# A change to a kernel

A Trainium2 kernel in raw Bass. Each change is traced through the code before it is run; then its result is given, and at the end why.

## The inputs

From the reference program:

~~~python
kernel_name = 'mk_seq_preln_d1_jaxref_r8_2adf8d'
~~~

The reference program's inputs, by name, type and shape:

~~~text
L0_attn_x: float32 [32, 256, 128]
L0_attn_w_in: float32 [384, 128]
L0_attn_b_in: float32 [384]
L0_attn_w_out: float32 [128, 128]
L0_attn_b_out: float32 [128]
L0_ffn_gate_w: float32 [16, 128]
L0_ffn_e_bias: float32 [16]
L0_ffn_gate_proj: float32 [16, 64, 128]
L0_ffn_up_proj: float32 [16, 64, 128]
L0_ffn_down_proj: float32 [16, 128, 64]
L0_ffn_shared_gate_w: float32 [64, 128]
L0_ffn_shared_up_w: float32 [64, 128]
L0_ffn_shared_down_w: float32 [128, 64]
~~~

## The kernel

This version passes the check below. Parts that the changes do not touch are left out, as marked.

~~~python
import math
import concourse.bass as bass
from concourse import mybir
from contextlib import ExitStack
FP32 = mybir.dt.float32
F32R = mybir.dt.float32r
BF16 = mybir.dt.bfloat16
FP16 = mybir.dt.float16
ALU = mybir.AluOpType
ACT = mybir.ActivationFunctionType
AX = mybir.AxisListType
EPS = 1e-5
MASKED = -1e30
MAX_UNIT = 1024.0
def build_block(nc, x, w_in, b_in, w_out, b_out, gate_w, e_bias, gate_proj, up_proj, down_proj,
                sh_gate, sh_up, sh_down, out):
    P = 128
    B, S, E = x.shape
    H, HD = 16, 8
    NE, I = gate_proj.shape[0], gate_proj.shape[1]
    TOK = 2 * S
    NT = TOK // P
    STEPS = B * S // TOK
# ... lines 24 to 38 left out
    for bank, blocks in enumerate(KEY_BANKS):
        at = 0
        for n in blocks:
            width = min(WIN, KB * (n + 1))
            KEYWIN[n] = (bank, at, KB * (n + 1) - width, width)
# ... lines 44 to 47 left out
    NCH = sum(CHUNKS)
    x_t = x.rearrange("b s e -> (b s) e").rearrange("(i t p) e -> i p t e", p=P, t=NT)
    out_t = out.rearrange("b s e -> (b s) e").rearrange("(i t p) e -> i p t e", p=P, t=NT)
    x1_d = nc.dram_tensor("x1_scratch", [STEPS, P, NT * E], FP32).ap()
    hl_d = nc.dram_tensor("qk_scratch", [2, 4, P, TOK], FP16).ap()
    wt_d = nc.dram_tensor("weight_scratch", [2, NE, TOK], FP32).ap()
    mx_d = nc.dram_tensor("max_scratch", [2, P, KB], FP16).ap()
    ctx = ExitStack()
    with ctx:
        def sb(name, shape, dt):
            return ctx.enter_context(nc.sbuf_tensor(name, shape, dt))
        def pb(name, shape, dt):
            return ctx.enter_context(nc.psum_tensor(name, shape, dt))
        def sem(name):
            return ctx.enter_context(nc.semaphore(name))
        ident = sb("ident", [P, P], FP32)
        repeat = sb("repeat", [P, P], BF16)
        edges = sb("edges", [P, 2, KB], BF16)
        headrow = sb("headrow", [P, C], FP32)
        repeat2 = sb("repeat2", [P, 2, TB], BF16)
        edges2 = sb("edges2", [P, 2, TB], BF16)
        eps = sb("eps", [P, NT], FP32)
        minus_half = sb("minus_half", [P, NT], FP32)
        wraw = sb("wraw", [P, 4, E], FP32)
        wT = sb("wT", [P, 4, P], FP32)
        bnat = sb("bnat", [P, 2], FP32)
        brow = sb("brow", [2, P], FP32)
        bqk = sb("bqk", [P, 2], FP32)
        bv = sb("bv", [P, 1], FP32)
        bvB = sb("bvB", [P, P], FP32)
        boB = sb("boB", [P, E], FP32)
        cvec = sb("cvec", [P, E], FP32)
        xin = [sb(f"xin{p}", [P, NT, E], FP32) for p in range(2)]
        stats = sb("stats", [P, NT, 6], FP32)
        meanvar = sb("meanvar", [P, NT, 2], FP32)
        veps = sb("veps", [P, NT], FP32)
        rstd = sb("rstd", [P, NT], FP32)
        xcent = sb("xcent", [P, NT, E], FP32)
        xhat = sb("xhat", [P, NT, E], FP32)
        xres = [sb(f"xres{p}", [P, NT, E], FP32) for p in range(2)]
        xT = sb("xT", [P, TOK], FP32)
        hl = sb("hl", [P, 2, 2, TOK], FP16)
        qdiag = sb("qdiag", [P, 2 * NB, C, KB], FP16)
        stacks = [sb(f"stacks{p}", [P, NE // 2 * TOK], FP32) for p in range(2)]
        qkstack = [t[:, 0:2 * G * TOK // 2].bitcast(FP16).rearrange("p (n g t) -> p n g t", n=2, g=G) for t in stacks]
        vdiag = [t[:, 2 * G * TOK // 2:NE // 2 * TOK].rearrange("p (n k) -> p n k", k=32) for t in stacks]
        spread = [t[:, :].rearrange("p (n t) -> p n t", t=TOK) for t in stacks]
        chunkmax = sb("chunkmax", [P, G, NCH], FP32)
        rowmax = sb("rowmax", [P, G, NB], FP32)
        rowmax16 = sb("rowmax16", [P, G * NB], FP16)
        rowmaxT = [sb(f"rowmaxT{b}", [P, KB], FP16) for b in range(2)]
        probs = [sb(f"probs{n}", [P, 512], FP32) for n in range(PAIRS)]
        tails = [sb(f"tails{n}", [P, 4 * TB], FP32) for n in range(2)]
        attT = sb("attT", [P, 2 * S], FP32)
        rden = sb("rden", [P, 2 * G * C], FP32)
        att = sb("att", [P, 2, P], FP32)
        attTn = sb("attTn", [P, 2 * P], FP32)
        x1 = [sb(f"x1_{p}", [P, NT, E], FP32) for p in range(2)]
        NP = NE // 2
        TOPK, SCALING = 4, 2.5
        CUT = -1.0
        DVE_OPS = 24
        UNIT = (1.0 + math.exp(-CUT)) / 2.0
        FILLER, TAKEN = -3e38, 3e38
        wgu_raw = sb("wgu_raw", [P, 2 * NP, E], FP32)
        wsh_raw = sb("wsh_raw", [P, E], FP32)
        wr_raw = sb("wr_raw", [NE, E], FP32)
        wd_raw = sb("wd_raw", [P, NE, I], FP32)
        wds_raw = sb("wds_raw", [P, I], FP32)
        bias = sb("bias", [P, NE], FP32)
        whigh = sb("whigh", [P, 2 * NP + 1, P], F32R)
        wlow = sb("wlow", [P, 2 * NP + 1, P], F32R)
        wrt = sb("wrt", [P, 2, NE], F32R)
        WHOLE = ()
        SPLIT = [p for p in range(NP) if p not in WHOLE]
        wd_high = sb("wd_high", [P, NP, E], F32R)
        wd_low = sb("wd_low", [P, NP, E], F32R)
        wd = sb("wd", [P, max(1, len(WHOLE)), E], FP32)
        product_high = [sb(f"product_high{n}", [P, TOK], F32R) for n in range(3)]
        product_low = [sb(f"product_low{n}", [P, TOK], F32R) for n in range(3)]
# ... lines 128 to 134 stand in the diff
        tanh_over = sb("tanh_over", [P, NT, NE], FP32)
        choice_copy = sb("choice_copy", [P, NT, NE], FP32)
        pair_sums = sb("pair_sums", [P, NT * 4, 6], FP32)
        group = sb("group", [P, NT, 4], FP32)
        later = sb("later", [P, 4, 4], FP32)
        at_least = sb("at_least", [P, NT, 4, 4], FP32)
        beats = sb("beats", [P, NT, 4, 4], FP32)
        wins = sb("wins", [P, NT, 4], FP32)
        masked0 = sb("masked0", [P, NT, NE + 8 - TOPK], FP32)
        needles = sb("needles", [P, NT, 8], FP32)
# ... lines 145 to 151 stand in the diff
        weightQ = [sb(f"weightQ{p}", [P, NE * NT], FP32) for p in range(2)]
        silu = [probs[n][:, :] for n in (0, 1)]
        weighted = [probs[n][:, :] for n in (2, 3)]
        inter = [probs[n][:, :] for n in (4, 5, 6)]
        assert (NP + 1) % 3 == 0
        yT = probs[7][:, :]
        result = [sb(f"result{p}", [P, NT, E], FP32) for p in range(2)]
        ps_max2 = pb("ps_max", [P, 2, 512], FP32)
        ps_max = [ps_max2[:, n, :] for n in range(2)]
        ps_sc2 = pb("ps_sc", [P, 2, 512], FP32)
        ps_sc = [ps_sc2[:, n, :] for n in range(2)]
        ps_att = pb("ps_att", [P, 512], FP32)
        ps_a = pb("ps_a", [P, 512], FP32)
        ps_b = pb("ps_b", [P, 512], FP32)
        ps_c = pb("ps_c", [P, 512], FP32)
        product = ps_b[:, :]
        ROUTE = NT * 2 * NE
        score = ps_a[:, 0:NT * NE].rearrange("p (t n) -> p t n", t=NT)
        choice = ps_a[:, NT * NE:2 * NT * NE].rearrange("p (t n) -> p t n", t=NT)
        silu_below = ps_a[:, ROUTE:ROUTE + NT * NE].rearrange("p (t n) -> p t n", t=NT)
# ... lines 172 to 177 stand in the diff
        brow_ready = sem("brow_ready")
        bqk_done = sem("bqk_done")
        bqk_ready = sem("bqk_ready")
        b_loaded = sem("b_loaded")
        bo_loaded = sem("bo_loaded")
        const_ready = sem("const_ready")
        ident_ready = sem("ident_ready")
        rows_ready = sem("rows_ready")
        consts_ready = sem("consts_ready")
        ffn_consts_ready = sem("ffn_consts_ready")
        cleared = sem("cleared")
        stacks_copied = sem("stacks_copied")
        rstd_ready = sem("rstd_ready")
        wt_done = sem("wt_done")
        wt_ready = sem("wt_ready")
        bv_ready = sem("bv_ready")
        cvec_done = sem("cvec_done")
        cvec_ready = sem("cvec_ready")
        buffers_ready = [sem(f"buffers_ready{p}") for p in range(2)]
        x_loaded = [sem(f"x_loaded{p}") for p in range(2)]
        pool_chain = sem("pool_chain")
        dve_chain = sem("dve_chain")
        stats_ready = sem("stats_ready")
        dve_passed = sem("dve_passed")
        sp_passed = sem("sp_passed")
        xhat_ready = sem("xhat_ready")
        xres_ready = sem("xres_ready")
        xtr_done = sem("xtr_done")
        xT_ready = sem("xT_ready")
        qk_done = sem("qk_done")
        high_ready = sem("high_ready")
        low_ready = sem("low_ready")
        qdiag_ready = sem("qdiag_ready")
        v_done = sem("v_done")
        vdiag_ready = sem("vdiag_ready")
        split_stored = [sem(f"split_stored{p}") for p in range(2)]
        consts2_ready = sem("consts2_ready")
        qk_loaded = [sem(f"qk_loaded{p}") for p in range(2)]
        max_full = sem("max_full")
        max_free = sem("max_free")
        rowmax_ready = sem("rowmax_ready")
        max_stored = [sem(f"max_stored{b}") for b in range(2)]
        max_loaded = [sem(f"max_loaded{b}") for b in range(2)]
        sc_full = sem("sc_full")
        probs_ready = sem("probs_ready")
        pv_done = sem("pv_done")
        attT_ready = sem("attT_ready")
        att_tr_done = sem("att_tr_done")
        att_ready = sem("att_ready")
        attn_tr_done = sem("attn_tr_done")
        attTn_ready = sem("attTn_ready")
        proj_done = sem("proj_done")
        x1_ready = sem("x1_ready")
        x1_stored = [sem(f"x1_stored{p}") for p in range(2)]
        rm_chain = sem("rm_chain")
        nd_chain = sem("nd_chain")
        ffn_loaded = sem("ffn_loaded")
        fw_done = sem("fw_done")
        fw_high = sem("fw_high")
        fw_low = sem("fw_low")
        xres_loaded = [sem(f"xres_loaded{p}") for p in range(2)]
        xh_ready = sem("xh_ready")
        xl_ready = sem("xl_ready")
        logit_done = sem("logit_done")
        clipped_ready = sem("clipped_ready")
        score_ready = sem("score_ready")
        score_done = sem("score_done")
        share_ready = sem("share_ready")
        weight_ready = sem("weight_ready")
        weightQ_ready = sem("weightQ_ready")
        weight_stored = [sem(f"weight_stored{p}") for p in range(2)]
        spread_loaded = [[sem(f"spread_loaded{p}_{half}") for half in range(2)] for p in range(2)]
        route_dve = sem("route_dve")
        g_done = sem("g_done")
        u_done = sem("u_done")
        silu_ready = sem("silu_ready")
        gated_ready = sem("gated_ready")
        down_done = sem("down_done")
        weighted_ready = sem("weighted_ready")
        product_high_ready = sem("product_high_ready")
# ... lines 258 to 263 left out
        WEIGHT_BANKS = [(("router",), NE), (("sh",), P)] + [(("gu", n), 4 * P) for n in range(0, 2 * NP, 4)]
# ... lines 265 to 295 left out
        def after(engine, semaphore, value):
            if value > 0:
                engine.wait_ge(semaphore, value)
# ... lines 299 to 439 left out
        def _(pool):
# ... lines 441 to 478 left out
            def residual(d):
                if not valid(d):
                    return
                after(pool, x1_ready, 2 * d - 2)
                pool.wait_ge(qdiag_ready, d + 1)
                pool.wait_ge(x_loaded[d % 2], 16 * (d // 2 + 1))
                nc.gpsimd.tensor_tensor(xres[d % 2][:, :, :], xin[d % 2][:, :, :],
                                        cvec[:, :].unsqueeze(1).to_broadcast([P, NT, E]), ALU.add
                                        ).then_inc(xres_ready, 1)
            inverse_deviation(0)
            pool.wait_ge(pool_chain, 2)
            pool.sem_inc(rstd_ready, 1)
            pool.sem_inc(pool_chain, 1)
            nc.gpsimd.memset(repeat[:, :], 0.0).then_inc(const_ready, 1)
            pool.wait_ge(const_ready, made())
            nc.gpsimd.memset(edges[:, :, :], 0.0).then_inc(const_ready, 1)
            pool.wait_ge(const_ready, made())
            for q in range(4):
                rows = slice(32 * q, 32 * q + 32)
                select(repeat[rows, :].rearrange("p (c k) -> p c k", c=C), ALU.not_equal, 0,
                       [[0, C], [-1, KB]], 1.0).then_inc(const_ready, 1)
                pool.wait_ge(const_ready, made())
                select(edges[rows, 0, :], ALU.is_ge, 0, [[1, KB]], MASKED, -1).then_inc(const_ready, 1)
                pool.wait_ge(const_ready, made())
                select(edges[rows, 1, :], ALU.is_ge, 0, [[-1, KB]], MASKED, 1).then_inc(const_ready, 1)
                pool.wait_ge(const_ready, made())
            pool.sem_inc(consts_ready, 1)
            pool.wait_ge(cvec_ready, 1)
            def other_constants():
                nc.gpsimd.memset(repeat2[:, :, :], 0.0).then_inc(const_ready, 1)
                pool.wait_ge(const_ready, made())
                nc.gpsimd.memset(edges2[:, :, :], 0.0).then_inc(const_ready, 1)
                pool.wait_ge(const_ready, made())
                for q in range(2):
                    rows = slice(TB * q, TB * q + TB)
                    select(repeat2[rows, :, :], ALU.not_equal, 0, [[0, 2], [-1, TB]], 1.0).then_inc(const_ready, 1)
                    pool.wait_ge(const_ready, made())
                    select(edges2[rows, 0, :], ALU.is_ge, 0, [[1, TB]], MASKED, -1).then_inc(const_ready, 1)
                    pool.wait_ge(const_ready, made())
                    select(edges2[rows, 1, :], ALU.is_ge, 0, [[-1, TB]], MASKED, 1).then_inc(const_ready, 1)
                    pool.wait_ge(const_ready, made())
                pool.sem_inc(consts2_ready, 1)
            def ffn_constants():
                nc.gpsimd.memset(masked0[:, :, :], FILLER).then_inc(const_ready, 1)
                pool.wait_ge(const_ready, made())
                nc.gpsimd.memset(needles[:, :, :], FILLER).then_inc(const_ready, 1)
                pool.wait_ge(const_ready, made())
                nc.gpsimd.memset(later[:, :, :], 1.0).then_inc(const_ready, 1)
                pool.wait_ge(const_ready, made())
                select(later[:, :, :], ALU.is_ge, -1, [[-1, 4], [1, 4]], 0.0, 0).then_inc(const_ready, 1)
                pool.wait_ge(const_ready, made())
                pool.sem_inc(ffn_consts_ready, 1)
            for i in range(STEPS):
                residual(i)
                if i == 0:
                    other_constants()
                layer_norm(i + 1)
                if i == 0:
                    ffn_constants()
            layer_norm(STEPS + 1)
            layer_norm(STEPS + 2)
            def scale_weight(d):
                if not valid(d):
                    return
                pool.wait_ge(share_ready, d + 1)
                after(pool, weightQ_ready, d)
                nc.gpsimd.tensor_tensor(weight[:, :, :].rearrange("p n t -> p t n"), chosen[:, :, :],
                                        share[:, :].unsqueeze(2).to_broadcast([P, NT, NE]), ALU.mult
                                        ).then_inc(weight_ready, 1)
            def weigh(d, p):
                n = (NP + 1) * d + p
                if p % (NP // 2) == 0:
                    pool.wait_ge(spread_loaded[d % 2][p // (NP // 2)], 32 * (d // 2 + 1))
                pool.wait_ge(silu_ready, n + 1)
                after(pool, gated_ready, n - 1 if p >= 2 else n - 2)
                nc.gpsimd.tensor_tensor(weighted[p % 2], silu[n % 2], spread[d % 2][:, p, :], ALU.mult
                                        ).then_inc(weighted_ready, 1)
            scale_weight(0)
            scale_weight(1)
            for d in range(STEPS):
# ... lines 559 to 571 stand in the diff
                if not valid(d):
                    return
                act.wait_ge(xtr_done, d + 1)
                after(act, qk_done, 2 * d)
                after(act, v_done, 4 * d)
                nc.scalar.copy(xT[:, :], ps_a[:, :]).then_inc(xT_ready, 1)
            def high_part(d, n):
                if not valid(d):
                    return
                after(act, split_stored[1 - d % 2], 32 * ((d + 1) // 2))
                if n == 1:
                    after(act, max_full, 8 * d)
                act.wait_ge(qk_done, 2 * d + n + 1)
                act.wait_ge(bqk_ready, 1)
                nc.scalar.activation(hl[:, 0, n, :], (ps_b, ps_c)[n][:, :], ACT.Identity, bias=bqk[:, n:n + 1]
                                     ).then_inc(high_ready, 1)
            def spread_v(d):
                if not valid(d):
                    return
                act.wait_ge(buffers_ready[d % 2], 1)
                act.wait_ge(v_done, 4 * d + 4)
                after(act, pv_done, 6 * (d - 1))
                src = ps_a[:, :].rearrange("p (t n e d) -> p t n e d", t=NT, n=PAIRS, e=2)
                for a in range(2):
                    for e in range(2):
                        dst = vdiag[d % 2][TB * e:TB * e + TB, :, 16 * e:16 * e + HD]
                        dst = dst.rearrange("p (t a n) d -> p t a n d", a=2, n=PAIRS)
                        last = nc.scalar.copy(dst[:, :, a], src[TB * a:TB * a + TB, :, :, e, :])
                last.then_inc(vdiag_ready, 1)
            def exps(d, u):
                if not valid(d):
                    return
                b, r = u // (C + 1), u % (C + 1)
                after(act, pv_done, 6 * d + 3 * b + (r // 2 - 2 if r < C else 0))
                for s in range(2):
                    act.wait_ge(sc_full, 2 * UNITS * d + 2 * u + s + 1)
                    dst = probs[2 * r + s] if r < C else tails[s]
                    nc.scalar.activation(dst[:, :], ps_sc[s][:, 0:dst.shape[1]], ACT.Exp, scale=SCALE
                                         ).then_inc(probs_ready, 1)
            def take_att(d, b):
                if not valid(d):
                    return
                act.wait_ge(pv_done, 6 * d + 3 * b + 3)
                after(act, att_tr_done, 2 * d + b)
                nc.scalar.copy(attT[:, :], ps_att[:, :]).then_inc(attT_ready, 1)
            def take_attn(d, b):
                if not valid(d):
                    return
                act.wait_ge(attn_tr_done, 2 * d + b + 1)
                after(act, proj_done, 2 * d + b)
                nc.scalar.copy(attTn[:, :], ps_c[:, 0:2 * P]).then_inc(attTn_ready, 1)
            act.wait_ge(wt_done, 1)
            for n in range(2):
                nc.scalar.copy(wT[:, n, :].rearrange("p (r d g) -> p g r d", r=C, d=HD),
                               ps_b[:, n * P:(n + 1) * P].rearrange("p (g r d) -> p g r d", r=C, d=HD))
            nc.scalar.copy(wT[:, 2:4, :].rearrange("p n k -> p (n k)"), ps_b[:, 2 * P:4 * P]).then_inc(wt_ready, 1)
            act.wait_ge(brow_done, 1)
            nc.scalar.copy(brow[:, :].rearrange("p (r d g) -> p g r d", r=C, d=HD),
                           ps_c[0:2, 0:P].rearrange("p (g r d) -> p g r d", r=C, d=HD)).then_inc(brow_ready, 1)
            act.wait_ge(b_loaded, 16 * 2)
            nc.scalar.copy(bvB[:, :], bv[:, 0:1].to_broadcast([P, P])).then_inc(bv_ready, 1)
            act.wait_ge(bqk_done, 1)
            nc.scalar.copy(bqk[:, :], ps_c[:, P:P + 2]).then_inc(bqk_ready, 1)
            def copy_vdiag():
                act.wait_ge(buffers_ready[0], 1)
                nc.scalar.copy(vdiag[1][:, :, :], vdiag[0][:, :, :]).then_inc(buffers_ready[1], 1)
                act.wait_ge(buffers_ready[1], 1)
            def body(i):
                now, prep = i - 1, i
                exps(now, 0)
                take_attn(now - 1, 1)
                exps(now, 1)
                high_part(prep, 0)
                exps(now, 2)
                high_part(prep, 1)
                exps(now, 3)
                exps(now, 4)
                if i == 0:
                    copy_vdiag()
                spread_v(prep)
# ... lines 652 to 668 left out
            def high_x(d):
# ... lines 670 to 674 left out
                nc.scalar.copy(xh[d % 3][:, :], (ps_att if d >= 3 else ps_a)[:, :]).then_inc(xh_ready, 1)
# ... lines 676 to 682 left out
            def silus(d, p):
# ... lines 684 to 688 left out
                elif before >= 0:
                    act.wait_ge(gated_ready, before + 1)
                rows = slice(0, P) if p < NP else slice(0, I)
                nc.scalar.activation(silu[n % 2][rows, :], ps_max[n % 2][rows, :], ACT.Silu).then_inc(silu_ready, 1)
            def high_product(d, p):
# ... lines 694 to 696 left out
                act.wait_ge(gated_ready, n + 1)
# ... lines 698 to 749 left out
        def _(dve):
# ... lines 751 to 879 left out
            def low_x(d):
# ... lines 881 to 883 left out
                tt(xl[d % 3][:, :], (ps_att if d >= 3 else ps_a)[:, :], xh[d % 3][:, :].bitcast(FP32), ALU.subtract
                   ).then_inc(xl_ready, 1)
            def sum_logits(d):
                dve.wait_ge(logit_done, d + 1)
                nc.vector.tensor_reduce(logit[:, :, :],
                                        ps_a[:, 0:NT * 2 * NE].rearrange("p (t a n) -> p t n a", t=NT, a=2),
                                        AX.X, ALU.add).then_inc(route_dve, 1)
            def clip(d):
                dve.wait_ge(route_dve, DVE_OPS * d + 1)
                nc.vector.tensor_scalar(below[:, :, :], logit[:, :, :], CUT, None, ALU.min).then_inc(route_dve, 1)
                nc.vector.tensor_scalar(over[:, :, :], logit[:, :, :], CUT, None, ALU.max).then_inc(clipped_ready, 1)
            def invert(d):
                dve.wait_ge(route_dve, DVE_OPS * d + 2)
                nc.vector.reciprocal(inverse[:, :, :], below[:, :, :]).then_inc(route_dve, 1)
            def choices(d):
                dve.wait_ge(score_ready, d + 1)
                dve.wait_ge(route_dve, DVE_OPS * d + 3)
                tt(silu_below, silu_below, inverse[:, :, :], ALU.mult).then_inc(route_dve, 1)
                dve.wait_ge(route_dve, DVE_OPS * d + 4)
# ... lines 903 to 906 left out
                for dst in (choice, choice_copy):
                    last = nc.vector.scalar_tensor_tensor(out=dst[:, :, :], in0=score[:, :, :], scalar=UNIT,
                                                          in1=bias[:, :].unsqueeze(1).to_broadcast([P, NT, NE]),
                                                          op0=ALU.mult, op1=ALU.add)
                last.then_inc(route_dve, 1)
            def sum_pairs(d):
                e4, copy4 = (c[:, :, :].rearrange(g4, g=4) for c in (choice, choice_copy))
                dve.wait_ge(route_dve, DVE_OPS * d + 5)
# ... lines 915 to 917 left out
            def sum_groups(d):
                dve.wait_ge(route_dve, DVE_OPS * d + 8)
# ... lines 920 to 922 left out
            def compare_groups(d):
                dve.wait_ge(route_dve, DVE_OPS * d + 10)
# ... lines 925 to 928 left out
            def count_wins(d):
                flat = "p t g e -> p t (g e)"
                dve.wait_ge(route_dve, DVE_OPS * d + 11)
# ... lines 932 to 934 left out
                dve.wait_ge(route_dve, DVE_OPS * d + 13)
                tt(at_least[:, :, :, :], exceeds, beats[:, :, :, :], ALU.max).then_inc(route_dve, 1)
                dve.wait_ge(route_dve, DVE_OPS * d + 14)
                nc.vector.tensor_reduce(wins[:, :, :], at_least[:, :, :, :], AX.X, ALU.add).then_inc(route_dve, 1)
            def mask_groups(d):
                dve.wait_ge(route_dve, DVE_OPS * d + 15)
# ... lines 941 to 944 left out
                dve.wait_ge(route_dve, DVE_OPS * d + 16)
                nc.vector.tensor_scalar_add(masked0[:, :, 0:NE], masked, 0.0).then_inc(route_dve, 1)
            def find_best(d):
                dve.wait_ge(route_dve, DVE_OPS * d + 17)
                dve.sem_inc(dve_passed, 1)
                for t in range(NT):
                    last = nc.vector.max(needles[:, t, :], masked0[:, t, 0:NE])
                last.then_inc(route_dve, 1)
            def mark_best(d):
                dve.wait_ge(route_dve, DVE_OPS * d + 18)
                nc.vector.tensor_scalar(needles[:, :, TOPK:8], masked[:, :, 0:8 - TOPK], 0.0, FILLER, ALU.mult, ALU.add
                                        ).then_inc(route_dve, 1)
                dve.wait_ge(route_dve, DVE_OPS * d + 19)
# ... lines 958 to 961 left out
            def choose_experts(d):
                dve.wait_ge(route_dve, DVE_OPS * d + 20)
                tt(picked[:, :, :], replaced[:, :, 0:NE], masked, ALU.not_equal).then_inc(route_dve, 1)
                dve.wait_ge(route_dve, DVE_OPS * d + 21)
                after(dve, weight_ready, d)
                tt(chosen[:, :, :], picked[:, :, :], score[:, :, :], ALU.mult).then_inc(route_dve, 1)
            def shares(d):
                dve.wait_ge(route_dve, DVE_OPS * d + 22)
                nc.vector.tensor_reduce(total[:, :], chosen[:, :, :], AX.X, ALU.add).then_inc(route_dve, 1)
                dve.wait_ge(route_dve, DVE_OPS * d + 23)
                nc.vector.tensor_scalar(total1[:, :], total[:, :], 1e-20 / UNIT, 1.0 / SCALING, ALU.add, ALU.mult
                                        ).then_inc(route_dve, 1)
                dve.wait_ge(route_dve, DVE_OPS * d + 24)
# ... lines 975 to 982 left out
            def gate(d, p):
# ... lines 984 to 992 left out
                tt(dst, weighted[p % 2], ps_sc[n % 2][:, :], ALU.mult).then_inc(gated_ready, 1)
# ... lines 994 to 998 left out
            def gate_shared(d):
# ... lines 1000 to 1002 left out
                tt(inter[NP % 3][0:I, :], silu[n % 2][0:I, :], ps_max[n % 2][I:2 * I, :], ALU.mult
                   ).then_inc(gated_ready, 1)
# ... lines 1005 to 1069 left out
            for d in range(STEPS):
                route, more = d + 2 < STEPS, d + 3 < STEPS
# ... lines 1072 to 1074 left out
                if more:
# ... lines 1076 to 1079 left out
                if more:
                    tile_statistics(STEPS + d + 3, 1)
                low_product(d, 1)
                if more:
# ... lines 1084 to 1125 left out
        def _(pe):
            mm = nc.tensor.matmul
            def transpose_x(d):
# ... lines 1129 to 1132 left out
                for t in range(NT):
                    last = nc.tensor.transpose(ps_a[:, t * P:(t + 1) * P], xhat[:, t, :], ident[:, :])
# ... lines 1135 to 1146 left out
            def project_v(d, t):
# ... lines 1148 to 1150 left out
                mm(ps_a[:, t * P:(t + 1) * P], xT[:, t * P:(t + 1) * P], wT[:, 2, :], start=True, stop=True
# ... lines 1152 to 1167 left out
                              **({"tile_position": pos} if pos else {}))
# ... lines 1169 to 1202 left out
            def mask2(s, cols, edge):
                rows = slice(TB * s, TB * s + TB)
                n = (cols.stop - cols.start) // TB
                return mm(ps_sc[s][:, cols].rearrange("p (n k) -> p n k", n=n),
# ... lines 1207 to 1209 left out
            def scores(d, u):
# ... lines 1211 to 1222 left out
                for at, (jj, m) in enumerate(pieces):
                    q0 = b * S + TB * m
                    for r in range(C):
                        s, e = r // 2, r % 2
                        rows = slice(32 * r, 32 * r + 32)
                        dst = ps_sc[s][TB * e:TB * e + TB, :].rearrange("p (n k) -> p n k", k=TB)
# ... lines 1229 to 1322 left out
                scores(now, 0)
                transpose_att(now - 1, 1)
                project_v(prep, 0)
                score_maxima(now, 7)
                scores(now, 1)
                transpose_attn(now - 1, 1)
                project_qk(prep, 0)
                project_att(now - 1, 1)
                scores(now, 2)
                project_v(prep, 3)
                project_qk(prep, 1)
                scores(now, 3)
                project_v(prep, 1)
                if i == 0:
                    pe.wait_ge(consts_ready, 1)
                score_maxima(prep, 0)
                attend(now, 0, 0)
                scores(now, 4)
                project_v(prep, 2)
                score_maxima(prep, 1)
                scores(now, 5)
                attend(now, 0, 1)
                score_maxima(prep, 2)
                attend_tails(now, 0)
                scores(now, 6)
                transpose_att(now, 0)
                score_maxima(prep, 3)
                scores(now, 7)
                transpose_attn(now, 0)
                attend(now, 1, 0)
                scores(now, 8)
                score_maxima(prep, 4)
                transpose_x(prep + 1)
                project_att(now, 0)
                scores(now, 9)
                score_maxima(prep, 5)
                attend(now, 1, 1)
                attend_tails(now, 1)
                score_maxima(prep, 6)
            def transpose_weight(n):
                what, bank = WEIGHT_BANKS[n][0], ps_max[n % 2]
                if n >= 2:
                    pe.wait_ge(fw_high, n - 1)
                    pe.wait_ge(fw_low, min(n - 1, N_SPLIT))
                if what[0] == "gu":
                    for t in range(4):
                        last = nc.tensor.transpose(bank[:, t * P:(t + 1) * P], wgu_raw[:, what[1] + t, :], ident[:, :])
                elif what[0] == "x":
                    pe.wait_ge(xhat_ready, STEPS + 1 + what[1])
                    for t in range(NT):
                        last = nc.tensor.transpose(bank[:, t * P:(t + 1) * P], xhat[:, t, :], ident[:, :])
                elif what[0] == "sh":
                    last = nc.tensor.transpose(bank[:, 0:P], wsh_raw[:, :], ident[:, :])
                elif what[0] == "router":
                    last = nc.tensor.transpose(bank[:, 0:NE], wr_raw[:, :], ident[0:NE, 0:NE])
                elif what[0] == "down":
                    for t in range(4):
                        n2 = 2 * (what[1] + t)
                        last = nc.tensor.transpose(bank[:, t * P:(t + 1) * P],
                                                   wd_raw[:, n2:n2 + 2, :].rearrange("p e i -> p (e i)"), ident[:, :])
                else:
                    last = nc.tensor.transpose(bank[0:I, 0:E], wds_raw[:, :], ident[:, :])
                last.then_inc(fw_done, 1)
            def transpose_x1(d):
                if not valid(d):
                    return
                pe.wait_ge(xhat_ready, STEPS + d + 1)
                if d == 0:
                    pe.wait_ge(vdiag_ready, STEPS)
                else:
                    pe.wait_ge(xl_ready, max(1, d - 2))
                    after(pe, result_ready, d - 3)
                bank = ps_a if d == 0 else ps_att
                for t in range(NT):
                    last = nc.tensor.transpose(bank[:, t * P:(t + 1) * P], xhat[:, t, :], ident[:, :])
                last.then_inc(xtr_done, 1)
            def route(d):
                if not valid(d):
                    return
                if d in BANK_OF_X:
# ... lines 1403 to 1409 stand in the diff
                    mm(ps_a[:, at:at + 2 * NE], xh[d % 3][:, cols], wrt[:, :, :].rearrange("p a n -> p (a n)"),
                       start=(t == 0), stop=False, skip_group_check=True)
                    last = mm(ps_a[:, at:at + NE], xl[d % 3][:, cols], wrt[:, 0, :],
                              start=False, stop=True, skip_group_check=True)
                last.then_inc(logit_done, 1)
# ... lines 1415 to 1425 stand in the diff
                    last.then_inc(g_done if bank is ps_max else u_done, 1)
            def down(d, p):
                if p == 0:
                    after(pe, yT_ready, d)
                if p < NP:
                    if p in SPLIT:
                        pe.wait_ge(product_low_ready, len(SPLIT) * d + SPLIT.index(p) + 1)
                        mm(ps_c[:, :], wd_high[:, p, :], product_high[p % 3][:, :], start=(p == 0), stop=False)
                        mm(ps_c[:, :], wd_high[:, p, :], product_low[p % 3][:, :], start=False, stop=False)
                        last = mm(ps_c[:, :], wd_low[:, p, :], product_high[p % 3][:, :], start=False, stop=False)
                    else:
                        pe.wait_ge(gated_ready, (NP + 1) * d + p + 1)
                        last = mm(ps_c[:, :], wd[:, WHOLE.index(p), :], inter[p % 3], start=(p == 0), stop=False)
                else:
                    pe.wait_ge(gated_ready, (NP + 1) * (d + 1))
                    last = mm(ps_c[:, :], wds[:, :], inter[p % 3][0:I, :], start=False, stop=True)
                last.then_inc(down_done, 1)
            def transpose_y(d):
                pe.wait_ge(yT_ready, d + 1)
                pe.wait_ge(xl_ready, min(d + 2, STEPS - 2))
                for t in range(NT):
                    last = nc.tensor.transpose(ps_att[:, t * P:(t + 1) * P], yT[:, t * P:(t + 1) * P], ident[:, :])
                last.then_inc(y_tr_done, 1)
            def last(now):
                scores(now, 0)
                transpose_att(now - 1, 1)
                score_maxima(now, 7)
                scores(now, 1)
                transpose_attn(now - 1, 1)
                project_att(now - 1, 1)
                scores(now, 2)
                pe.wait_ge(ffn_loaded, 16 * 8)
                pe.wait_ge(max_free, 8 * STEPS)
                transpose_x1(0)
                transpose_weight(0)
                transpose_weight(1)
                scores(now, 3)
                attend(now, 0, 0)
                scores(now, 4)
                pe.wait_ge(fw_low, 1)
                route(0)
                transpose_weight(2)
                scores(now, 5)
                attend(now, 0, 1)
                attend_tails(now, 0)
                transpose_weight(3)
                scores(now, 6)
                transpose_att(now, 0)
                transpose_weight(4)
                scores(now, 7)
                transpose_attn(now, 0)
                transpose_weight(5)
                attend(now, 1, 0)
                scores(now, 8)
                project_att(now, 0)
                transpose_weight(6)
                scores(now, 9)
                transpose_weight(7)
                attend(now, 1, 1)
                attend_tails(now, 1)
                transpose_weight(8)
                transpose_weight(9)
                route(1)
                transpose_att(now, 1)
                transpose_attn(now, 1)
                project_att(now, 1)
                transpose_weight(10)
            body(0)
            pe.wait_ge(consts2_ready, 1)
            for i in range(1, STEPS):
                body(i)
            last(STEPS - 1)
            pe.wait_ge(x1_ready, 2 * STEPS)
            pe.wait_ge(probs_ready, 2 * UNITS * STEPS)
            pe.wait_ge(fw_high, len(WEIGHT_BANKS))
            pe.wait_ge(fw_low, N_SPLIT)
            for d in range(STEPS):
                for p in range(NP + 1):
                    up(d, p)
                    n = (NP + 1) * d + p - 3
                    if n >= 0:
                        down(n // (NP + 1), n % (NP + 1))
                    if p == 1:
# ... lines 1509 to 1515 stand in the diff
            transpose_y(STEPS - 1)
_INS = ["L0_attn_x", "L0_attn_w_in", "L0_attn_b_in", "L0_attn_w_out", "L0_attn_b_out",
        "L0_ffn_gate_w", "L0_ffn_e_bias", "L0_ffn_gate_proj", "L0_ffn_up_proj", "L0_ffn_down_proj",
        "L0_ffn_shared_gate_w", "L0_ffn_shared_up_w", "L0_ffn_shared_down_w"]
def kernel(**inputs):
    import numpy as _np
    import concourse.bacc as _bacc
    from concourse import mybir as _mybir
    from concourse.bass_utils import run_bass_kernel_spmd as _run
    nc = _bacc.Bacc("TRN2", target_bir_lowering=False, num_devices=1)
    arrays, args = {}, []
    for name in _INS:
        a = _np.ascontiguousarray(inputs[name])
        arrays[f"in_{name}_dram"] = a
        args.append(nc.dram_tensor(f"in_{name}_dram", a.shape, _mybir.dt.from_np(a.dtype), kind="ExternalInput").ap())
    shape = inputs["L0_attn_x"].shape
    args.append(nc.dram_tensor("out_dram", shape, _mybir.dt.float32, kind="ExternalOutput").ap())
    build_block(nc, *args)
    r = _run(nc, [arrays], core_ids=[0])
    return r.results[0]["out_dram"]
~~~

## The check

Each version is built for the chip and then run in the instruction-level simulator with its race detector on. The run must end, and the outputs must be finite and agree with the reference within bounds. A version can fail by a data race, a semaphore race, a deadlock, NaN or inf, wrong values, a read of memory that it has not written, or a refusal by the build. The simulator fills memory that was never written with NaN and refuses most reads of bytes that still belong to an earlier tile.

## Change 1, to the kernel above

~~~diff
--- before.py
+++ after.py
@@ -128,7 +128,6 @@
         wds = sb("wds", [I, E], FP32)
         xh = [sb(f"xh{p}", [P, TOK], F32R) for p in range(3)]
         xl = [sb(f"xl{p}", [P, TOK], F32R) for p in range(3)]
-        logit = sb("logit", [P, NT, NE], FP32)
         below = sb("below", [P, NT, NE], FP32)
         over = sb("over", [P, NT, NE], FP32)
         inverse = sb("inverse", [P, NT, NE], FP32)
@@ -145,7 +144,6 @@
         replaced = sb("replaced", [P, NT, NE + 8 - TOPK], FP32)
         picked = sb("picked", [P, NT, NE], FP32)
         chosen = sb("chosen", [P, NT, NE], FP32)
-        total = sb("total", [P, NT], FP32)
         total1 = sb("total1", [P, NT], FP32)
         share = sb("share", [P, NT], FP32)
         weight = sb("weight", [P, NE, NT], FP32)
@@ -172,6 +170,9 @@
         masked = ps_a[:, ROUTE + NT * NE:ROUTE + 2 * NT * NE].rearrange("p (t n) -> p t n", t=NT)
         exceeds = ps_a[:, ROUTE + 2 * NT * NE:ROUTE + 3 * NT * NE].rearrange("p (t g e) -> p t g e", t=NT, g=4)
         reaches = ps_a[:, ROUTE + 3 * NT * NE:ROUTE + 4 * NT * NE].rearrange("p (t g e) -> p t g e", t=NT, g=4)
+        SPARE = ROUTE + 4 * NT * NE + NT * 4
+        logit = ps_a[:, SPARE:SPARE + NT * NE].rearrange("p (t n) -> p t n", t=NT)
+        total = ps_a[:, SPARE + NT * NE:SPARE + NT * NE + NT]
         rival = ps_a[:, ROUTE + 4 * NT * NE:ROUTE + 4 * NT * NE + NT * 4].rearrange("p (t g) -> p t g", t=NT)
         w_loaded = sem("w_loaded")
         brow_done = sem("brow_done")
@@ -559,13 +560,14 @@
                 more = d + 3 < STEPS
                 for p in range(NP):
                     weigh(d, p)
-                    if p == 1 and more:
+                    if p == 0 and d > 0:
+                        scale_weight(d + 1)
+                    if p == 2 and more:
                         inverse_deviation(STEPS + d + 3)
-                    if p == 2 and more:
+                    if p == 4 and more:
                         centre(STEPS + d + 3)
-                    if p == 3 and more:
+                    if p == 7 and more:
                         normalise(STEPS + d + 3)
-                scale_weight(d + 2)
         @block.scalar
         def _(act):
             def transpose_out(d):
@@ -1403,7 +1405,7 @@
                     pe.wait_ge(fw_low, BANK_OF_X[d] + 1)
                 else:
                     pe.wait_ge(xl_ready, max(1, d - 1))
-                after(pe, route_dve, DVE_OPS * (d - 1) + 22)
+                after(pe, route_dve, DVE_OPS * (d - 1) + 24)
                 for t in range(NT):
                     at = t * 2 * NE
                     cols = slice(t * P, (t + 1) * P)
@@ -1415,11 +1417,14 @@
             def up(d, p):
                 n = (NP + 1) * d + p
                 after(pe, silu_ready, n - 1)
-                after(pe, gated_ready, n - 1)
+                if p == 1:
+                    after(pe, gated_ready, n - 1)
                 if p == 0 and d >= 3:
                     pe.wait_ge(xl_ready, d - 1)
                 slot = n % 2
                 for q, bank in ((p, ps_max), (NP + p, ps_sc)) if p < NP else ((2 * NP, ps_max),):
+                    if bank is ps_sc:
+                        after(pe, gated_ready, n - 1)
                     mm(bank[slot][:, :], whigh[:, q, :], xh[d % 3][:, :], start=True, stop=False)
                     mm(bank[slot][:, :], whigh[:, q, :], xl[d % 3][:, :], start=False, stop=False)
                     last = mm(bank[slot][:, :], wlow[:, q, :], xh[d % 3][:, :], start=False, stop=True)
@@ -1509,7 +1514,7 @@
                         route(d + 2)
                     if p == 4 and d > 0:
                         transpose_y(d - 1)
-                    if p == 7:
+                    if p == NP:
                         transpose_x1(d + 3)
             for p in range(NP - 2, NP + 1):
                 down(STEPS - 1, p)
~~~

### Trace

1. The hunks, in order.
 - SBUF `logit` and `total` are deleted.
 - Both names return as views of `ps_a` from column `SPARE`.
 - In the Pool loop, `scale_weight(d + 2)` after the loop becomes `scale_weight(d + 1)` at `p == 0`, `d > 0`. The three layer-norm pieces move from p = 1, 2, 3 to p = 2, 4, 7.
 - `route` waits for `route_dve` at `+ 24` instead of `+ 22`.
 - `up` waits for `gated_ready` before `ps_max` only at `p == 1`, and otherwise only before `ps_sc`.
 - `transpose_x1(d + 3)` moves from p = 7 to p = NP.

2. Sizes. `ps_a` has 512 columns and is read whole into `xT` of width TOK, so TOK = 512 and NT = 4. The four-group layout, the 4-bank weight loops and `(NP + 1) % 3 == 0` fit NE = 16, NP = 8. ROUTE = 128, and the views are score 0:64, choice 64:128, silu_below 128:192, masked 192:256, exceeds 256:320, reaches 320:384, rival 384:400. SPARE = 128 + 256 + 16 = 400, giving logit 400:464 and total 464:468. Nothing overlaps, and the 2 KiB bank ends at 512.

3. Is each operand legal? `sum_logits` has one PSUM input and writes fp32 to PSUM. `clip` reads `logit` as its only tensor input. `shares` reduces SBUF `chosen` into `total`, and `total1` then reads `total` alone. The Trainium skill's PSUM page limits VectorE to one PSUM tensor input and to 4-byte writes, and all of these comply. Any further reader of `logit` or `total` would be in omitted lines. The printed consumers use SBUF `below`, `over` and `total1`.

4. Are the new bytes written before they are read? `clip` waits for `DVE_OPS * d + 1`, the increment of `sum_logits`. `total` is increment 23, and its reader waits for `+ 23`. Both reads are held on completion.

5. Can PE touch the bank while DVE uses it? `total` is written as operation 23 and read as operation 24. The old wait of 22 would let `route(d + 1)` collide with both. The new wait, `DVE_OPS * (d - 1) + 24`, comes after the last read of `total`. For d = 1 it is 24, and for d = 2 it is 48. `start=True` clears bits rather than data, and logit is dead by then.

6. Other users of `ps_a` in the tail: `transpose_x1(0)` fills it, `high_x` and `low_x` read it, and `route(0)` waits for `xl_ready >= 1`. `sum_logits(0)` waits for `logit_done`, so it follows that. Later `transpose_x1` and `transpose_y` calls use `ps_att`.

7. Does ScalarE collide now that `clip` reads the bank? It writes `silu_below` from clipped data. The increment `clipped_ready` sits on the second `clip` operation, after both reads of logit. The ScalarE wait is not printed; the semaphore named for that hand-over covers both reads. `invert` touches only SBUF.

8. Could the stricter route wait deadlock? PE in `last` holds at `route(1)` until `shares(0)` has done operation 24, before `transpose_att(now, 1)`. A DVE attention step that needs that transpose, placed between operations 22 and 24 of d = 0, would close a cycle. `shares` itself waits only for 22, 23 and 24 in the printed lines. The order of its call is left out, so no cycle can be shown. In the main loop `route(d + 2)` at p = 1 needs `shares(d + 1)`, whose logits were issued in the previous trip.

9. `ps_max` in `up`. Slot n%2 was last used by n-2. For an ordinary expert its only reader is `silus`, and `silu_ready >= n - 1` covers that. The shared unit at n = 9d+8 is also read by `gate_shared` through `ps_max[n % 2][I:2 * I, :]`. Its slot returns at 9d+10, which is p = 1 of the next trip. There the kept wait is `gated_ready >= 9d + 9`, exactly the increment of `gate_shared`.

10. `ps_sc` in `up`. At n = 2, `gated_ready >= 1` covers gate 0. At n = 9, the previous user of slot 1 is n = 7, and `>= 8` covers it. At n = 10, slot 0 was last used by n = 6, covered by `>= 9`. The final shared unit uses no `ps_sc`. Both banks are protected before their `start=True` matmul.

11. Did anything lean on the removed early wait? `g_done` no longer implies `gated_ready >= n - 1`. The SBUF `silu` ring is a suspect: `silus` could overwrite a value still to be read. It has its own wait, `act.wait_ge(gated_ready, before + 1)`, in one printed branch; the other branch is not shown. `weighted` is guarded separately: at p >= 2 by `n - 1`, and at p = 0 and 1 its previous user is n-3, which needs `n - 2`.

12. Which steps does `scale_weight` cover? The calls are 0 and 1 first, then 2 at d = 1, 3 at d = 2, up to STEPS-1 at d = STEPS-2. STEPS at the last d returns through `valid`. No step is lost or doubled.

13. Does its new place deadlock? `choose_experts(3)` waits for `weight_ready >= 3`, which now follows `weigh(1, 0)`. That needs `silu_ready >= 10`, `gated_ready >= 7` and the spread of d = 1. `route(3)` is issued at p = 1 of d = 1, after `up(1, 0)`, so no gate of this trip is a prerequisite. The weightQ transfer is left out. If it waits for `weight_ready` d+3 in trip d+1, it is met after the first silu of that trip. A wait within trip d ahead of a gate would be dangerous, but no printed line shows one.

14. Layer norm. `normalise(STEPS + d + 3)` now follows `weigh(d, 7)`, which needs `silu_ready >= 9d + 8` and `gated_ready >= 9d + 6`. `transpose_x1` at p = 8 comes after `up(d, 8)` and `down(d, 5)`, so PE has already issued expert 7 and these can be satisfied. `high_x(d + 3)` ahead of `silus(d, 7)` would close a cycle; that order is omitted. The later transpose also puts the reload of `xh[d % 3]` behind `up(d, 8)`, its last reader. `xhat` was last read by the transpose of trip d-1.

15. Weighing. No printed line yields a fault. The riskiest new access is `total` in `ps_a` against the next `route`, closed by the `+ 24`. The relaxed `ps_max` reuse is closed by the `p == 1` wait. What remains is a deadlock through unseen DVE or ScalarE order, or a wait leaning on `g_done`. The forecast is a pass.

Verdict before the run: it passes the check (chance of passing: 80 in 100).

### Result

The version passed the check. It also gave the right result on a Trainium2 chip.

## Why change 1 passed

A near version failed with a data race:

~~~text
PsumBankConflict: PSUM bank conflict (core 0): PE WRITE(ps_a) and the earlier DVE WRITE(ps_a) both use PSUM bank 5, partitions 0-31, and nothing orders them: the earlier instruction is DVE instruction #817 and engine PE is only synchronized with DVE instructions through #816.
Prior Instruction I-5395 : DVE TensorReduce wait:S[route_dve]>=46 out=[dt.float32@ps_a_set+464:[[512, 128], [1, 4]]] in=[dt.float32@chosen_set:[[64, 128], [16, 4], [1, 16]]] op=AluOpType.add axis=AxisListType.X  update:S[route_dve]++1
[cut]
~~~

From that version to this one:

~~~diff
--- before.py
+++ after.py
@@ -1406,5 +1406,5 @@
                 else:
                     pe.wait_ge(xl_ready, max(1, d - 1))
-                after(pe, route_dve, DVE_OPS * (d - 1) + 22)
+                after(pe, route_dve, DVE_OPS * (d - 1) + 24)
                 for t in range(NT):
                     at = t * 2 * NE
~~~

The riskiest edit moves `total` from SBUF into `ps_a`, the bank that the next `route` overwrites. With SBUF `total`, the last printed DVE access to that bank was operation 22, where `tt(chosen...)` reads `score`, so a PE wait of `+ 22` sufficed. Now the reduction in `shares` writes `ps_a` as operation 23, and the operation making `total1` reads it as operation 24. `after(pe, route_dve, DVE_OPS * (d - 1) + 24)` holds PE until both complete.

The near version kept `+ 22`. Its message shows a DVE TensorReduce waiting for `route_dve` >= 46 = 24 * 1 + 22. It reads `chosen_set` and writes `ps_a_set+464`, which is `SPARE + NT * NE` = 400 + 64. This is `total` in `shares(1)`, #817. PE was synchronized only through #816, matching the old wait of `route(2)`, also 46. The PE write is therefore likely that route's matmul; its instruction is cut from the message. Its output lies in columns 0 to 127, so the bytes differ and only bank 5 is shared.

The deciding rule is in the message and in the Trainium skill's PSUM page: different engines must be kept apart by bank and quadrant, not by address. That page says a real overlap raises `PSUM_COLLISION`. The near version on a chip: not run.

The trace in hindsight. The forecast was right. Step 5 decided it: `total` is operations 23 and 24, and the new wait is 24 for d = 1 and 48 for d = 2. It also predicted the near version's fault under the old 22. Steps 9 and 10 close the relaxed `up` waits from printed lines: `gated_ready >= 9d + 9` is the increment of `gate_shared`, and the `ps_sc` wait stays. Steps 7, 8, 11, 13 and 14 left doubts on omitted ScalarE, DVE or transfer lines. The pass shows no deadlock in the simulated run, nor any race it reported there through the `silu` ring or `clipped_ready`; the right chip result agrees but does not prove every ordering.

To carry over. When a scratch value moves from SBUF into a PSUM bank that another engine reuses, recount the last access to the bank, not to the old bytes, and check that the other engine's wait reaches that count.
